# A change to a kernel

A Trainium2 kernel in raw Bass for eight cores. Each change is traced through the code before it is run; then its result is given, and at the end why.

## The inputs

From the reference program:

~~~python
kernel_name = 'mk_seq_preln_d1_jaxref_2048_915ad6'
~~~

The reference program's inputs, by name, type and shape, before any split over the cores:

~~~text
L0_attn_hidden_states: float32 [4, 2048, 2048]
L0_attn_qkv_w: float32 [6144, 2048]
L0_attn_out_w: float32 [2048, 2048]
L0_attn_gate_w: float32 [2048, 2048]
L0_attn_norm_w: float32 [2048]
L0_ffn_Wr: float32 [2048, 7]
L0_ffn_br: float32 [7]
L0_ffn_gate_bias: float32 [7]
L0_ffn_Wup: float32 [7, 2048, 2048]
L0_ffn_bup: float32 [7, 2048]
L0_ffn_Wgate: float32 [7, 2048, 2048]
L0_ffn_bgate: float32 [7, 2048]
L0_ffn_Wdown: float32 [7, 2048, 2048]
L0_ffn_bdown: float32 [7, 2048]
L0_ffn_Wsu: float32 [2048, 2048]
L0_ffn_bsu: float32 [2048]
L0_ffn_Wsg: float32 [2048, 2048]
L0_ffn_bsg: float32 [2048]
L0_ffn_Wsd: float32 [2048, 2048]
L0_ffn_bsd: float32 [2048]
~~~

## The kernel

This version passes the check below. Parts that the changes do not touch are left out, as marked.

~~~python
import contextlib
import itertools
import numpy as np
import concourse.bass as bass
import concourse.mybir as mybir
from concourse.bass_utils import run_bass_kernel_spmd
F32 = mybir.dt.float32
BF16 = mybir.dt.bfloat16
I32 = mybir.dt.int32
AF = mybir.ActivationFunctionType
ALU = mybir.AluOpType
H, D, BS, HID, NE = 32, 64, 256, 2048, 7
T = 1024
EPS = 1e-5
_nc_cache = [None]
def _host_consts():
    base = 1.0 / 2.0 ** (8.0 / H)
    rate = base ** (np.arange(H, dtype=np.float64) + 1.0)
    factor = 1.0 - 0.0 / (H - 1 + 1e-05) + 1e-05
    slope = rate * factor
    r1 = np.arange(1, BS + 1, dtype=np.float64)
# ... lines 22 to 24 left out
    qdF = np.zeros((4, 128, 4 * BS), np.float32)
    for hp in range(16):
        for p_ in range(128):
            qdF[hp // 4, p_, (hp % 4) * BS:(hp % 4 + 1) * BS] = qd[2 * hp + p_ // 64]
    t_ = np.arange(T, dtype=np.float64)
    kdP = np.exp(-slope[None, :] * (T - 1 - t_[:, None])).reshape(8, 128, H).transpose(1, 0, 2)
    kdO = np.tile(kd.T.reshape(2, 128, H), (4, 1, 1)).transpose(1, 0, 2)
    dist = np.arange(BS)[None, :] - np.arange(BS)[:, None]
    ddT = np.zeros((4, 128, 8, 384), np.float64)
# ... lines 34 to 37 left out
    bdv = np.zeros((128, 16), np.float32)
    for ghp in range(16):
        bdv[0:64, ghp] = bd[2 * ghp]
        bdv[64:128, ghp] = bd[2 * ghp + 1]
# ... lines 42 to 58 stand in the diff
        return _nc_cache[0]
    import ml_dtypes
    qdF_h, kdP_h, kdO_h, ddT_h, bdv_h = _host_consts()
    nc = bass.Bass("TRN2", target_bir_lowering=False, dynamic_dma_scratch_size=8192)
    def din(name, shape):
        return nc.dram_tensor("i_" + name, shape, F32, kind="ExternalInput").ap()
# ... lines 65 to 73 left out
    wup_h = din("wup", [NE, 16, 128, 2048])
    wgt_h = din("wgt", [NE, 16, 128, 2048])
    wdn_h = din("wdn", [NE, 4, 4, 128, 2048])
# ... lines 77 to 86 left out
    br_h = din("br", [128, 56])
    gb_h = din("gb", [128, 56])
    y_h = nc.dram_tensor("y", [T, HID], F32, kind="ExternalOutput").ap()
    ident_f_h = nc.inline_tensor(np.eye(128, dtype=np.float32), "identf_inl").ap()
    ident_b_h = nc.inline_tensor(np.eye(128, dtype=ml_dtypes.bfloat16), "identb_inl").ap()
    onesb_h = nc.inline_tensor(np.ones((128, 1), dtype=ml_dtypes.bfloat16), "onesb_inl").ap()
    _bsel = np.zeros((33, 128), dtype=ml_dtypes.bfloat16)
    _bsel[0, :] = 1.0
    _bsel[32, :] = 1.0
# ... lines 96 to 105 stand in the diff
    kdO_hh = nc.inline_tensor(kdO_h, "kdO_inl").ap()
    ddT_hh = nc.inline_tensor(ddT_h.astype(ml_dtypes.bfloat16), "ddT_inl").ap()
    bdv_hh = nc.inline_tensor(bdv_h, "bdv_inl").ap()
    stack = contextlib.ExitStack()
    def sb(name, shp, dt):
        return stack.enter_context(nc.sbuf_tensor(name, shp, dt))
    def psum(name, shp, dt=F32):
        return stack.enter_context(nc.psum_tensor(name, shp, dt))
    def sem(name):
        return stack.enter_context(nc.semaphore(name))
    ident_f = sb("ident_f", [128, 128], F32)
# ... lines 117 to 120 left out
    bgtP = sb("bgtP", [128, 112], F32)
    bsuP = sb("bsuP", [128, 16], F32)
# ... lines 123 to 133 stand in the diff
    R1 = sb("R1", [128, 16384], BF16)
    R2 = sb("R2", [128, 16384], BF16)
# ... lines 136 to 139 left out
    PC = psum("PC", [128, 512])
# ... lines 141 to 145 left out
    PSUM = {"PA": PA, "PC": PC, "PD": PD, "PE": PE_, "PT": PT,
            "PA0": PA[:, 0:512], "PA1": PA[:, 512:1024], "U0": PD[:, 0:512], "U1": PD[:, 512:1024],
            "U2": PE_[:, 0:512], "U3": PE_[:, 512:1024]}
    SAME = {"PA": ("PA0", "PA1"), "PA0": ("PA",), "PA1": ("PA",), "PD": ("U0", "U1"), "PE": ("U2", "U3"),
# ... lines 150 to 171 left out
    xg = xn + [sb(f"xg{i}", [128, 2048], BF16) for i in range(2, 4)]
    ssd = sb("ssd", [128, 8], F32)
    rms8 = sb("rms8", [128, 8], F32)
    rt = sb("rt", [128, 56 * 10], F32)
    sel = sb("sel", [128, 56], BF16)
    rv = sb("rv", [128, 96], F32)
# ... lines 178 to 185 stand in the diff
    probsTb = sb("probsTb", [7, 1024], BF16)
    with contextlib.ExitStack() as resid:
# ... lines 188 to 190 left out
    with contextlib.ExitStack() as experts:
        R4 = experts.enter_context(nc.sbuf_tensor("R4", [128, 16384], BF16))
    with contextlib.ExitStack() as final:
        yb = [final.enter_context(nc.sbuf_tensor(f"yb{i}", [128, 512], F32)) for i in range(4)]
# ... lines 195 to 200 stand in the diff
    kp = [group[0][0], group[0][2]]
    vp = [group[0][1], group[0][3]]
# ... lines 203 to 209 left out
    full = {b: sem("full_" + b) for b in PSUM}
    freed = {b: sem("freed_" + b) for b in PSUM}
    const_in = sem("const_in")
    x_in = [sem(f"x_in{i}") for i in range(4)]
    slot_in = [sem(f"slot_in{i}") for i in range(len(SLOT))]
# ... lines 215 to 230 stand in the diff
    fin_in = [sem(f"fin_in{i}") for i in range(4)]
    yb_step = sem("yb_step")
# ... lines 233 to 244 left out
    v_rt = sem("v_rt")
# ... lines 246 to 252 left out
    lno_sd = sem("lno_sd")
    lno_step = sem("lno_step")
# ... lines 255 to 261 stand in the diff
    slabs = []
    for n in range(4):
# ... lines 264 to 272 left out
    slabs += [(key, src, j % 10 if j % 10 < 2 else j % 10 + 8) for j, (key, src) in enumerate(own)]
    slabs += [(("gate", m), wg_h[m], (m + 2) % 6) for m in range(16)]
# ... lines 275 to 291 stand in the diff
    slab_src = {}
    prior = {}
# ... lines 294 to 300 left out
        in_slot[i] = key
# ... lines 302 to 308 stand in the diff
    OB = ["U0", "U1", "U2", "U3"]
# ... lines 310 to 321 left out
    def wait_full(eng, key):
        bank, n = use[key]
        eng.wait_ge(full[bank], n)
        return PSUM[bank]
    def wait_freed(eng, key):
        bank, n = use[key]
        eng.wait_ge(freed[bank], n)
    def tensor_program(t):
        rot = [0]
        seen = {}
        def begin(bank, key):
            for other in (bank,) + SAME[bank]:
                if nth[other] > seen.get(other, 0):
                    t.wait_ge(freed[other], nth[other])
                    seen[other] = nth[other]
            nth[bank] += 1
            use[key] = (bank, nth[bank])
            return PSUM[bank]
# ... lines 340 to 343 left out
        def project(key, slab, rhs, ready=None, shapes=None):
# ... lines 345 to 347 left out
            P = begin(bank, key)
            for kc in range(16):
                if ready is not None:
                    ready(kc)
                for hh in range(2):
                    dst = P[:, hh * 512:(hh + 1) * 512]
# ... lines 354 to 359 left out
            m.then_inc(full[bank], 1)
            slab_last[slab] = key
        def token_rows(key, bank, stat, slab4, ready=None, shape=None, bias=None):
            P = begin(bank, key)
# ... lines 364 to 374 left out
            m.then_inc(full[bank], 1)
            for q in range(4):
                slab_last[slab4(q)] = key
        def token_pair(e, n, pair, banks, ready=None):
            P = [begin(bank, ("dn", e, n, i)) for i, bank in zip(pair, banks)]
# ... lines 380 to 387 left out
            for k in range(2):
                m[k].then_inc(full[banks[k]], 1)
            for q in range(4):
                slab_last["dn", e, n, q] = ("dn", e, n, pair[1])
        def transposes(key, src, cols, ident, bank="PT"):
            P = begin(bank, key)
            P = PCb if bank == "PC" else P
            for j, c0 in enumerate(cols):
                m = t.transpose(P[:, j * 128:(j + 1) * 128], src[:, c0:c0 + 128], ident[:, :])
            m.then_inc(full[bank], 1)
        def half_chunk(key, bank, slab, hh):
            w = slab_ready(slab)
            P = begin(bank, key)
# ... lines 401 to 404 left out
            m.then_inc(full[bank], 1)
# ... lines 406 to 417 left out
        def prefix_states(n):
# ... lines 419 to 427 left out
            m.then_inc(full["PC"], 1)
# ... lines 429 to 442 left out
        def scores(n, i):
# ... lines 444 to 459 left out
            m.then_inc(full["PA"], 1)
        def mix(n, i):
# ... lines 462 to 472 left out
            for hs in range(2):
# ... lines 474 to 480 left out
                m = t.matmul(PC[b0:b0 + 64, 0:256], S_bf[b0:b0 + 64, (n * 4 + c) * 64:(n * 4 + c + 1) * 64],
                             qqd[b0:b0 + 64, c * 1024 + blk * 256:c * 1024 + (blk + 1) * 256],
                             start=False, stop=True, tile_position=(64, 64) if hs == 1 else None,
                             skip_group_check=True)
# ... lines 485 to 489 left out
            m.then_inc(full["PC"], 1)
# ... lines 491 to 496 left out
        def sum_squares(mc):
# ... lines 498 to 503 left out
            m.then_inc(full["PT"] if mc == 15 else sq_used, 1)
        unit = 0
        for n in range(4):
            for u in range(24):
# ... lines 508 to 515 left out
                if n == 0 and u == 1:
                    t.wait_ge(const_in, CONSTS)
# ... lines 518 to 538 left out
        def logits(tc):
            for h2 in range(2):
                wait_freed(t, ("xnT", tc, h2))
            if tc == 0:
                t.wait_ge(wr_in, 16)
                begin("PC", "logits")
# ... lines 545 to 547 left out
            if tc == 7:
                m.then_inc(full["PC"], 1)
# ... lines 550 to 563 left out
        def gather_T(e, i):
# ... lines 565 to 567 left out
            transposes(("xgT", e, i), xg[b], [((i % 2) * 8 + j) * 128 for j in range(8)], ident_b,
                       "PC" if e == 0 and i % 2 == 1 else "PT")
        for mc in range(ALONE):
            if mc == 2:
                t.wait_ge(v_rt, 13)
                begin("PC", "rank")
                t.matmul(PC[:, 0:56], tri[:, :], sel[:, :], start=True, stop=False, skip_group_check=True)
                for d in range(1, 8):
                    t.matmul(PC[:, d * 7:56], ones[:, :], sel[:, 0:(8 - d) * 7], start=False, stop=(d == 7),
                             skip_group_check=True)
# ... lines 578 to 585 stand in the diff
                        tc = 4 * pa + j
# ... lines 587 to 596 stand in the diff
                    gather_T(0, 8 * (mc - ALONE + 2) + i)
        regs = [t.alloc_register(f"cnt{i}") for i in range(12)]
        one = t.alloc_register("one")
        t.reg_mov(one, 1)
        shapes = [t.shape_register(i) for i in range(10)]
# ... lines 602 to 609 left out
        def u_ready(kc):
            wait_freed(t, ("up", e, kc))
        def g_ready(kc):
# ... lines 613 to 620 stand in the diff
                    project(("gt", NE, k - 16), ("gt", NE, k - 16), R2, su_ready if k == 16 else None)
        DB = ["PA0", "PA1", "PC"]
        PAIR_BANKS = [("PA0", "PA1"), ("U0", "U1"), ("U2", "U3")]
        turn_db = 0
        for e in range(NE):
            X, U = (R3, R4) if e % 2 == 0 else (R4, R3)
            load_counts(e)
            for i in range(16):
# ... lines 629 to 645 stand in the diff
                t.wait_ge(bsd_done, 4)
                wait_freed(t, ("prT", 0))
                wait_freed(t, ("prT", 1))
            t.matmul(P[:, 0:512], bsel[0:33, :], bsd2[0:33, n * 512:(n + 1) * 512], start=False, stop=False)
            return t.matmul(P[:, 0:512], probsTb[0:7, tc * 128:(tc + 1) * 128],
                            bdnS[:, n * 512:(n + 1) * 512], start=False, stop=True)
        t.wait_ge(sg_done, 16)
        for n in range(4):
            for tc in range(8):
                token_rows(("dn", NE, n, tc), DB[turn_db % 3],
                           lambda kc: R1[:, kc * 1024 + tc * 128:kc * 1024 + (tc + 1) * 128],
                           lambda q: ("dn", NE, n, q), None, None, lambda P: down_bias(P, n, tc))
                turn_db += 1
    def vector_program(v):
        X = mybir.AxisListType.X
# ... lines 661 to 667 left out
        def ln_T_copy(i, h2):
            wait_full(v, ("lnT", i, h2))
            v.tensor_copy(eight(R2 if i < 8 else R1, h2, i % 8), chunks8(PT[:, :])).then_inc(freed["PT"], 1)
        v.memset(epsc[:, 0:1], EPS).then_inc(eps_set, 1)
        for i in range(8):
# ... lines 673 to 679 left out
            v.wait_ge(lnp_step, 4 * i + 3)
# ... lines 681 to 688 stand in the diff
            v.bn_aggr(agg, per512).then_inc(lno_stat, 1)
        def own_pair(p):
# ... lines 691 to 694 left out
            v.scalar_tensor_tensor(nbl[:, i:i + 2], mvl[:, 2 * i:2 * i + 4].rearrange("p (a b) -> p a b", b=2)[:, :, 0],
                                   -1.0, rl[:, i:i + 2], ALU.mult, ALU.mult).then_inc(lno_step, 1)
        def keep_state(n):
# ... lines 698 to 701 left out
            m.then_inc(freed["PC"], 1)
# ... lines 703 to 707 left out
        for u in range(64):
            kind, n, tc = prefix_unit(u)
            if kind == "kp":
                wait_freed(v, (kind, n, tc))
                piece = kp[n % 2][:, tc * 512:(tc + 1) * 512].rearrange("p (h d) -> p h d", d=64)
                v.tensor_tensor(piece, piece, kdP[:, tc * 32 + n * 8:tc * 32 + n * 8 + 8].unsqueeze(2)
                                .broadcast_to([128, 8, 64]), ALU.mult).then_inc(kkd_done, 1)
# ... lines 715 to 722 left out
        def decay_queries(n, c):
# ... lines 724 to 729 left out
            v.tensor_tensor(qqd[:, c * 1024:(c + 1) * 1024].rearrange("p (b t) -> p b t", t=256),
                            q_fm[:, c * 1024:(c + 1) * 1024].rearrange("p (b t) -> p b t", t=256),
                            qdF[:, c * 256:(c + 1) * 256].unsqueeze(1).broadcast_to([128, 4, 256]),
                            ALU.mult).then_inc(qqd_done, 1)
        def mask(n, i):
# ... lines 735 to 740 left out
            v.tensor_tensor(awT[i % 2][:, :].rearrange("p (a b) -> p a b", b=384),
                            PA[:, :].rearrange("p (a b) -> p a b", b=512)[:, :, 0:384],
                            ddT[:, c * 768:(c + 1) * 768].rearrange("p (a b) -> p a b", b=384),
                            ALU.mult).then_inc(freed["PA"], 1)
        def update_state(n, i):
            ch = n * 4 + i % 4
            v.wait_ge(io_read, 12 * n + i + 1)
            for b0 in (0, 64):
                S64 = S_sb[b0:b0 + 64, ch * 64:(ch + 1) * 64]
                m = v.scalar_tensor_tensor(S64, S64, bdv[b0:b0 + 64, ch:ch + 1],
                                           PC[b0:b0 + 64, 256 + b0:320 + b0], ALU.mult, ALU.add)
            m.then_inc(freed["PC"], 1)
# ... lines 753 to 765 left out
        for n in range(4):
            for u in range(24):
                if n == 0 and u == 1:
                    keep_state(3)
                if u in (10, 12, 14, 16):
                    mc = (u - 10) // 2
                    wait_full(v, ("kT", n, mc))
                    if n == 0 and mc == 0:
                        v.wait_ge(const_in, CONSTS)
                    v.tensor_tensor(
# ... lines 776 to 779 left out
                        .unsqueeze(3).broadcast_to([128, 8, 2, 64]), ALU.mult).then_inc(freed["PT"], 1)
                if n >= 1:
                    attend(n - 1, u)
        for u in range(32):
            if u % 2 == 1:
# ... lines 785 to 789 left out
                v.scalar_tensor_tensor(R3c, R3c, nwP[:, mc:mc + 1], sig[mc % 2], ALU.mult, ALU.mult
# ... lines 791 to 794 left out
        def chunk_T(key, dst, h2, t0):
# ... lines 796 to 801 stand in the diff
        for n in range(4):
            for tc in range(8):
                piece = x2[:, tc * 2048 + n * 512:tc * 2048 + (n + 1) * 512]
                P = wait_full(v, ("out", n, tc))
                v.scalar_tensor_tensor(piece, P[:, 0:512], rms8[:, tc:tc + 1], piece, ALU.mult, ALU.add
                                       ).then_inc(freed[use["out", n, tc][0]], 1)
# ... lines 808 to 810 left out
                if n == 3:
# ... lines 812 to 820 left out
                    v.scalar_tensor_tensor(mv[:, tc * 4 + 3:tc * 4 + 4], m0, -1.0, r0,
                                           ALU.mult, ALU.mult).then_inc(st2, 1)
# ... lines 823 to 825 left out
        def tile56(i):
# ... lines 827 to 836 stand in the diff
        v.tensor_tensor(BG, G, gbB[:, :], ALU.add).then_inc(v_rt, 1)
        v.wait_ge(v_rt, 1)
        v.reduce_max(rv[:, 0:8], per_expert(BG), axis=X).then_inc(v_rt, 1)
        v.wait_ge(v_rt, 2)
        v.tensor_tensor(per_expert(TA), per_expert(BG), per_token(0), ALU.is_equal).then_inc(v_rt, 1)
        v.wait_ge(v_rt, 3)
        v.tensor_tensor(TB, TA, rev, ALU.mult).then_inc(v_rt, 1)
        v.wait_ge(v_rt, 4)
        v.reduce_max(rv[:, 8:16], per_expert(TB), axis=X).then_inc(v_rt, 1)
        v.wait_ge(v_rt, 5)
        v.tensor_tensor(per_expert(O1), per_expert(rev), per_token(1), ALU.is_equal).then_inc(v_rt, 1)
        v.wait_ge(v_rt, 6)
        v.scalar_tensor_tensor(BG2, O1, -1e30, BG, ALU.mult, ALU.add).then_inc(v_rt, 1)
        v.wait_ge(v_rt, 7)
        v.reduce_max(rv[:, 16:24], per_expert(BG2), axis=X).then_inc(v_rt, 1)
        v.wait_ge(v_rt, 8)
        v.tensor_tensor(per_expert(TA), per_expert(BG2), per_token(2), ALU.is_equal).then_inc(v_rt, 1)
        v.wait_ge(v_rt, 9)
        v.tensor_tensor(TB, TA, rev, ALU.mult).then_inc(v_rt, 1)
        v.wait_ge(v_rt, 10)
        v.reduce_max(rv[:, 24:32], per_expert(TB), axis=X).then_inc(v_rt, 1)
        v.wait_ge(v_rt, 11)
        v.tensor_tensor(per_expert(O2), per_expert(rev), per_token(3), ALU.is_equal).then_inc(v_rt, 1)
        v.wait_ge(v_rt, 12)
        v.tensor_tensor(sel[:, :], O1, O2, ALU.add).then_inc(v_rt, 1)
        v.tensor_tensor(TA, G, O1, ALU.mult).then_inc(v_rt, 1)
        v.wait_ge(v_rt, 14)
        v.reduce_sum(rv[:, 32:40], per_expert(TA), axis=X).then_inc(v_rt, 1)
        v.tensor_tensor(TB, G, O2, ALU.mult).then_inc(v_rt, 1)
        v.wait_ge(v_rt, 16)
        v.reduce_sum(rv[:, 40:48], per_expert(TB), axis=X).then_inc(v_rt, 1)
# ... lines 868 to 898 stand in the diff
        v.tensor_scalar(nC, nC, 0.0, 128.0, ALU.max, ALU.min).then_inc(v_rt, 1)
        v.tensor_scalar(nE[:, :, 2:10], nE[:, :, 2:10], 511.0, 1.0, ALU.mult, ALU.add).then_inc(v_rt, 1)
        v.wait_ge(v_rt, 32)
        v.reduce_sum(nE[:, :, 0:2], nF[0:1, 96:152].rearrange("o (e h c) -> o e h c", h=2, c=4), axis=X).then_inc(v_rt, 1)
        v.wait_ge(v_rt, 33)
# ... lines 904 to 927 stand in the diff
                    v.tensor_tensor(R1c, R1c, R2[:, (k - 16) * 1024:(k - 15) * 1024], ALU.mult).then_inc(sg_done, 1)
        for i in range(16):
# ... lines 930 to 941 stand in the diff
                    if e or n:
                        v.wait_ge(eo_out[i], 16 * (4 * e + n))
                    v.tensor_copy(eoS[i][:, :], P[:, 0:512]).then_inc(freed[use["dn", e, n, i][0]], 1)
# ... lines 945 to 952 left out
                                        ).then_inc(bsd_done, 1)
# ... lines 954 to 960 stand in the diff
            if j >= 4:
                v.wait_ge(y_out[k], 16 * (j // 4))
            v.scalar_tensor_tensor(yb[k][:, :], ep[0][k][:, :], rv[:, 56 + tc:57 + tc], x2p[k][:, :],
                                   ALU.mult, ALU.add).then_inc(yb_step, 1)
            v.wait_ge(yb_step, 2 * j + 1)
            v.scalar_tensor_tensor(yb[k][:, :], ep[1][k][:, :], rv[:, 64 + tc:65 + tc], yb[k][:, :],
                                   ALU.mult, ALU.add).then_inc(yb_step, 1)
            v.wait_ge(yb_step, 2 * j + 2)
            P = wait_full(v, ("dn", NE, n, tc))
            v.tensor_tensor(yb[k][:, :], yb[k][:, :], P[:, 0:512], ALU.add).then_inc(freed[use["dn", NE, n, tc][0]], 1)
    def scalar_program(a):
        def evict(key, dst, func, **kw):
            P = wait_full(a, key)
            a.activation(dst, P[:, :], func, **kw).then_inc(freed[use[key][0]], 1)
# ... lines 975 to 979 left out
        def ln_T_copy(i):
            wait_full(a, ("lnT", i, 1))
            a.activation(eight(R2, 1, i), chunks8(PCb), AF.Identity).then_inc(freed["PC"], 1)
# ... lines 983 to 1003 left out
        def attend(n, u):
            for i in events_at(u):
                if i >= 1:
                    wait_full(a, ("io", n, i - 1))
                    blk, ch = (i - 1) // 4, n * 4 + (i - 1) % 4
                    a.activation(R3[:, ch * 1024 + blk * 256:ch * 1024 + (blk + 1) * 256], PC[:, 0:256],
                                 AF.Identity).then_inc(io_read if blk < 3 else freed["PC"], 1)
# ... lines 1011 to 1036 left out
        a.activation(ssd[:, :], PTf[:, 0:8], AF.Sqrt, scale=1.0 / 2048.0, bias=epsc[:, 0:1]
                     ).then_inc(freed["PT"], 1)
        def xn_evict(tc):
            wait_full(a, ("xnT", tc, 1))
            a.activation(eight(R1, 1, tc), PT[:, :].rearrange("p (a f) -> p a f", f=128),
                         AF.Identity).then_inc(freed["PT"], 1)
        for tc in range(8):
# ... lines 1044 to 1046 left out
            if tc >= 2:
                a.wait_ge(xn_out[tc % 2], 16 * (tc // 2))
# ... lines 1049 to 1054 left out
        def gated(e, dst, mc):
            evict(("gt", e, mc), dst[:, mc * 1024:(mc + 1) * 1024], AF.Silu,
                  bias=bgtP[:, e * 16 + mc:e * 16 + mc + 1] if e < NE else bsgP[:, mc:mc + 1])
# ... lines 1058 to 1065 stand in the diff
                    gated(NE, R1, k - 16)
        for mc in range(ALONE):
            upped(NE, R2, mc)
            if mc == 3:
                a.wait_ge(v_rt, 18)
                a.activation(rv[:, 56:64], rv[:, 48:56], AF.Sigmoid).then_inc(a_rt, 1)
                a.activation(rv[:, 64:72], rv[:, 48:56], AF.Sigmoid, scale=-1.0).then_inc(a_rt, 1)
        a.wait_ge(x2_out, 128)
        for e in range(NE):
# ... lines 1075 to 1095 stand in the diff
                wait_full(g, ("xgT", e, 2 * (i - 4) + 1))
            elif e > 0:
# ... lines 1098 to 1104 stand in the diff
        def scatters(e, n):
            for i in itertools.chain(*PAIRS):
                wait_freed(g, ("dn", e, n, i))
                g.indirect_dma_start(out=eo_d[n],
                                     out_offset=bass.IndirectOffsetOnAxis(ap=dstI[:, e * 8 + i:e * 8 + i + 1], axis=0),
                                     in_=eoS[i][:, :], in_offset=None,
                                     bounds_check=last_pair, oob_is_err=False).then_inc(eo_out[i], 16)
# ... lines 1112 to 1128 left out
        for j, (key, _) in enumerate(tail):
            if j == 6:
                g.wait_ge(x2_out, 128)
# ... lines 1132 to 1149 stand in the diff
                continue
            if p[0] == "gt" and p[1] < NE - 1 and p[2] == 0:
                for i in range(4):
                    gather(p[1] + 1, i)
            if p[0] == "dn" and p[3] == 0:
# ... lines 1155 to 1159 left out
                if p[1] < NE - 1 and p[2] < 2:
                    gather(p[1] + 1, 2 * p[2] + 4)
                    gather(p[1] + 1, 2 * p[2] + 5)
            load_slab(key)
    def store_y(s, j):
        n, tc = j // 8, j % 8
        wait_freed(s, ("dn", NE, n, tc))
        s.dma_start(out=y_h[tc * 128:(tc + 1) * 128, n * 512:(n + 1) * 512], in_=yb[j % 4][:, :]
                    ).then_inc(y_out[j % 4], 16)
    def sync_program(s):
# ... lines 1170 to 1176 left out
        for i in range(1, 4):
            load_x(i)
# ... lines 1179 to 1186 stand in the diff
            s.dma_start(out=dst[:, :], in_=src).then_inc(const_in, 16)
        for i in range(12, 16):
# ... lines 1189 to 1198 left out
        for tc in range(8):
            wait_freed(s, ("out", 3, tc))
# ... lines 1201 to 1208 stand in the diff
        for i in range(8):
            s.wait_ge(eo_out[i], 16 * 4 * NE)
        s.wait_ge(x2_out, 128)
# ... lines 1212 to 1237 left out
def _prep_host(inputs):
    def tile_w(Wt):
        K, M = Wt.shape
        return np.ascontiguousarray(
            Wt.reshape(16, 128, M // 128, 128).transpose(2, 1, 0, 3).reshape(M // 128, 128, 2048),
            dtype=np.float32)
    def row_w(Wt):
        return np.ascontiguousarray(
            Wt.reshape(4, 4, 128, 4, 512).transpose(3, 0, 2, 1, 4).reshape(4, 4, 128, 2048), dtype=np.float32)
    def col_pack(v):
        return np.ascontiguousarray(np.asarray(v, np.float32).reshape(16, 128).T)
    qkv = np.asarray(inputs["L0_attn_qkv_w"], np.float32).reshape(H, 3, D, HID)
# ... lines 1250 to 1254 left out
    com["wg"] = tile_w(np.ascontiguousarray(np.asarray(inputs["L0_attn_gate_w"], np.float32).T))
    com["wo"] = row_w(np.asarray(inputs["L0_attn_out_w"], np.float32).T)
    Wr = np.asarray(inputs["L0_ffn_Wr"], np.float32)
# ... lines 1258 to 1277 left out
def kernel(**inputs):
# ... lines 1279 to 1281 left out
    zeros = np.zeros((T, HID), np.float32)
# ... lines 1283 to 1295 left out
~~~

## The check

Each version is built for the chip and then run in the instruction-level simulator with its race detector on. The run must end, and the outputs must be finite and agree with the reference within bounds. A version can fail by a data race, a semaphore race, a deadlock, NaN or inf, wrong values, a read of memory that it has not written, or a refusal by the build. The simulator fills memory that was never written with NaN and refuses most reads of bytes that still belong to an earlier tile.

## Change 1, to the kernel above

~~~diff
--- before.py
+++ after.py
@@ -42,17 +42,15 @@
     return (qdF, np.ascontiguousarray(kdP.reshape(128, 256), dtype=np.float32),
             np.ascontiguousarray(kdO.reshape(128, 256), dtype=np.float32), ddT.reshape(4, 128, 3072), bdv)
 def _route_consts():
-    rc = np.zeros((128, 140), np.float32)
+    rc = np.zeros((128, 129), np.float32)
     for tc in range(8):
         for e in range(NE):
             rc[:, tc * 7 + e] = NE - e
-            rc[:, 56 + tc * 7 + e] = e * 1024
+            rc[:, 56 + tc * 7 + e] = tc
     for j in range(8):
-        rc[:, 132 + j] = 128.0 * (2 * (j % 4) + j // 4)
-    p_ = np.arange(128)
-    for tc in range(8):
-        rc[:, 116 + tc] = tc * 128 + p_
-        rc[:, 124 + tc] = 1024 + tc * 128 + p_
+        rc[:, 112 + j] = 128.0 * (2 * (j % 4) + j // 4)
+        rc[:, 120 + j] = 2 * (j % 4) + j // 4
+    rc[:, 128] = np.arange(128)
     return rc
 def build_nc():
     if _nc_cache[0] is not None:
@@ -96,10 +94,10 @@
     bsel_h = nc.inline_tensor(_bsel, "bsel_inl").ap()
     tri_h = nc.inline_tensor(np.triu(np.ones((128, 128)), 1).astype(ml_dtypes.bfloat16), "tri_inl").ap()
     ones_h = nc.inline_tensor(np.ones((128, 128), dtype=ml_dtypes.bfloat16), "ones_inl").ap()
+    iota1_h = nc.inline_tensor(np.tile(np.arange(1, 129), (128, 1)).astype(ml_dtypes.bfloat16), "iota1_inl").ap()
     rc_h = nc.inline_tensor(_route_consts(), "rc_inl").ap()
     x2_d = nc.dram_tensor("x2_d", [T, HID], F32).ap()
     xn_d = nc.dram_tensor("xn_d", [T, HID], BF16).ap()
-    tab_d = nc.dram_tensor("tab_d", [NE * 1024, 1], F32).ap()
     eo_d = [nc.dram_tensor(f"eo_d{n}", [2 * T, 512], F32).ap() for n in range(4)]
     qdF_hh = nc.inline_tensor(qdF_h, "qdF_inl").ap()
     kdP_hh = nc.inline_tensor(kdP_h, "kdP_inl").ap()
@@ -123,11 +121,11 @@
     bsgP = sb("bsgP", [128, 16], F32)
     brB = sb("brB", [128, 56], F32)
     gbB = sb("gbB", [128, 56], F32)
-    rc = sb("rc", [128, 140], F32)
+    rc = sb("rc", [128, 129], F32)
     tri = sb("tri", [128, 128], BF16)
     ones = sb("ones", [128, 128], BF16)
     bsel = sb("bsel", [33, 128], BF16)
-    tabL = sb("tabL", [56, 128], F32)
+    iota1 = sb("iota1", [128, 128], BF16)
     nF = sb("nF", [1, 152], F32)
     wrS = sb("wrS", [128, 112], BF16)
     epsc = sb("epsc", [128, 1], F32)
@@ -178,8 +176,9 @@
     st = sb("st", [128, 192], F32)
     mv = sb("mv", [128, 32], F32)
     sd = sb("sd", [128, 8], F32)
-    idx = sb("idx", [128, 16], I32)
-    idxb = [sb(f"idxb{i}", [128, 16], I32) for i in range(3)]
+    rank_i = [sb(f"rank_i{i}", [128, 56], I32) for i in range(3)]
+    rank_f = [sb(f"rank_f{i}", [128, 56], F32) for i in range(3)]
+    rank_q = sb("rank_q", [128, 56], BF16)
     nI = sb("nI", [1, 84], I32)
     dstI = sb("dstI", [128, 56], I32)
     tokI = sb("tokI", [128, 56], I32)
@@ -195,6 +194,8 @@
         x2p = [final.enter_context(nc.sbuf_tensor(f"x2p{i}", [128, 512], F32)) for i in range(4)]
         ep = [[final.enter_context(nc.sbuf_tensor(f"ep{j}_{i}", [128, 512], F32)) for i in range(4)]
               for j in range(2)]
+    placeL = [xg[2][:, i * 1024:i * 1024 + 896] for i in range(2)]
+    placeV = xg[3][:, 0:1344]
     SLOT = ring + slot26 + slot6 + [R2[:, i * 2048:(i + 1) * 2048] for i in range(8)]
     SLOT += [qqd[:, 0:2048], qqd[:, 2048:4096]]
     SLOT += [group[1][2 + i // 2][:, (i % 2) * 2048:(i % 2 + 1) * 2048] for i in range(4)]
@@ -215,16 +216,14 @@
     x2_in = sem("x2_in")
     x2_out = sem("x2_out")
     xn_out = [sem("xn_out0"), sem("xn_out1")]
-    tab_zero = sem("tab_zero")
     bsd_in = sem("bsd_in")
     bsd_done = sem("bsd_done")
     st2 = sem("st2")
     a_st2 = sem("a_st2")
     xn_done = sem("xn_done")
-    tab_clear = sem("tab_clear")
-    tab_put = sem("tab_put")
-    tab_in = sem("tab_in")
-    tab_idx = sem("tab_idx")
+    nF_clear = sem("nF_clear")
+    place_done = sem("place_done")
+    place_used = sem("place_used")
     xg_zero = sem("xg_zero")
     xg_in = [sem(f"xg_in{i}") for i in range(4)]
     eo_out = [sem(f"eo_out{i}") for i in range(8)]
@@ -255,7 +254,7 @@
     ident_in = sem("ident_in")
     io_read = sem("io_read")
     rms_step = sem("rms_step")
-    ALONE = 13
+    ALONE = 7
     nth = {b: 0 for b in PSUM}
     use = {}
     slab_last = {}
@@ -275,17 +274,23 @@
     slabs += [(("out", n, q), wo_h[n, q], j + 10 if j < 8 else (j - 8 if j < 14 else j - 4))
               for j, (n, q) in enumerate(itertools.product(range(4), range(4)))]
     shared = [(("up", NE, m), wsu_h[m]) for m in range(16)] + [(("gt", NE, m), wsg_h[m]) for m in range(16)]
-    def shared_after(e, stage):
-        k = ALONE + 3 * e + stage
-        return [k] if k < 32 else []
+    SPOTS = [(e, 0, i) for e in range(1, NE) for i in (7, 15)]
+    SPOTS += [(e, 1, i) for e in range(1, NE) for i in (7, 15)]
+    SPOTS += [(e, 2, i) for e in range(1, NE - 1) for i in (1, 3)]
+    SPOTS.sort()
+    def shared_after(e, stage, i):
+        if (e, stage, i) not in SPOTS:
+            return []
+        n, k = 32 - ALONE, SPOTS.index((e, stage, i))
+        return [ALONE + j for j in range(n) if j * len(SPOTS) // n == k]
     tail = shared[:ALONE]
     for e in range(NE):
-        tail += [(("up", e, m), wup_h[e, m]) for m in range(16)]
-        tail += [shared[k] for k in shared_after(e, 0)]
-        tail += [(("gt", e, m), wgt_h[e, m]) for m in range(16)]
-        tail += [shared[k] for k in shared_after(e, 1)]
-        tail += [(("dn", e, n, q), wdn_h[e, n, q]) for n in range(4) for q in range(4)]
-        tail += [shared[k] for k in shared_after(e, 2)]
+        for m in range(16):
+            tail += [(("up", e, m), wup_h[e, m])] + [shared[k] for k in shared_after(e, 0, m)]
+        for m in range(16):
+            tail += [(("gt", e, m), wgt_h[e, m])] + [shared[k] for k in shared_after(e, 1, m)]
+        for n in range(4):
+            tail += [(("dn", e, n, q), wdn_h[e, n, q]) for q in range(4)] + [shared[k] for k in shared_after(e, 2, n)]
     tail += [(("dn", NE, n, q), wsd_h[n, q]) for n in range(4) for q in range(4)]
     slabs += [(key, src, j % 10) for j, (key, src) in enumerate(tail)]
     slot_of = {}
@@ -302,7 +307,7 @@
     PAIRS = [(0, 7), (4, 3), (1, 6), (5, 2)]
     consts = [(kdO, kdO_hh), (bdv, bdv_hh), (ident_f, ident_f_h), (onesb, onesb_h),
               (nwP, nwP_h), (bupP, bupP_h), (bgtP, bgtP_h), (bsuP, bsuP_h), (bsgP, bsgP_h),
-              (brB, br_h), (gbB, gb_h), (rc, rc_h), (tri, tri_h), (ones, ones_h), (bsel, bsel_h)]
+              (brB, br_h), (gbB, gb_h), (rc, rc_h), (iota1, iota1_h), (tri, tri_h), (ones, ones_h), (bsel, bsel_h)]
     CONSTS = 16 * len(consts)
     PROJ = ["PD", "PE"]
     PB = ["U0", "U1", "U2", "U3", "PA0", "PA1"]
@@ -578,8 +583,18 @@
                 for d in range(8):
                     m = t.matmul(PC[:, 64:71], ones[:, :], sel[:, d * 7:(d + 1) * 7], start=(d == 0), stop=(d == 7))
                 m.then_inc(full["PC"], 1)
-            if mc == 5:
-                t.wait_ge(v_rt, 38)
+            if mc == 4:
+                t.wait_ge(v_rt, 28)
+                begin("PC", "tab")
+                for tc in range(8):
+                    t.wait_ge(place_done, tc + 1)
+                    for e in range(NE):
+                        m = t.matmul(PC[:, e * 24:(e + 1) * 24], placeL[tc % 2][:, e * 128:(e + 1) * 128],
+                                     placeV[:, (tc * 7 + e) * 24:(tc * 7 + e + 1) * 24],
+                                     start=(tc == 0 and e == 0), stop=(tc == 7), skip_group_check=True)
+                    m.then_inc(place_used if tc < 7 else full["PC"], 1)
+            if mc == 6:
+                t.wait_ge(v_rt, 44)
                 for pa in range(2):
                     P = begin(("PA0", "PA1")[pa], ("prT", pa))
                     for j in range(4):
@@ -587,10 +602,6 @@
                         m = t.transpose(P[0:7, j * 128:(j + 1) * 128], rt[:, 7 * 56 + tc * 7:7 * 56 + (tc + 1) * 7],
                                         ident_f[:, :])
                     m.then_inc(full[("PA0", "PA1")[pa]], 1)
-            if mc == 10:
-                t.wait_ge(tab_in, 16)
-                begin("PC", "tab")
-                t.transpose(PC[:, 0:56], tabL[0:56, :], ident_f[0:56, 0:56]).then_inc(full["PC"], 1)
             project(("up", NE, mc), ("up", NE, mc), R1)
             if mc >= ALONE - 2:
                 for i in range(8):
@@ -613,8 +624,8 @@
             t.wait_ge(g_done, 16 * e + kc + 1)
         def su_ready(kc):
             wait_freed(t, ("up", NE, kc))
-        def beside(e, stage):
-            for k in shared_after(e, stage):
+        def beside(e, stage, i):
+            for k in shared_after(e, stage, i):
                 if k < 16:
                     project(("up", NE, k), ("up", NE, k), R1)
                 else:
@@ -629,17 +640,17 @@
                 wait_freed(t, ("xgT", e, i))
             for mc in range(16):
                 project(("up", e, mc), ("up", e, mc), X, None, shapes[0:2])
-            beside(e, 0)
+                beside(e, 0, mc)
             for mc in range(16):
                 project(("gt", e, mc), ("gt", e, mc), U, u_ready if mc == 0 else None, shapes[0:2])
-            beside(e, 1)
+                beside(e, 1, mc)
             for n in range(4):
                 for p, pair in enumerate(PAIRS):
                     token_pair(e, n, pair, PAIR_BANKS[turn_db % 3], g_ready if n == 0 and p == 0 else None)
                     turn_db += 1
                     if e < NE - 1:
                         gather_T(e + 1, n * 4 + p)
-            beside(e, 2)
+                beside(e, 2, n)
         def down_bias(P, n, tc):
             if n == 0 and tc == 0:
                 t.wait_ge(bdn_in, 16)
@@ -681,8 +692,7 @@
             v.scalar_tensor_tensor(nbl[:, i:i + 1], mvl[:, 2 * i:2 * i + 1], -1.0, rl[:, i:i + 1],
                                    ALU.mult, ALU.mult).then_inc(lnp_step, 1)
         ln_T_copy(7, 0)
-        v.memset(tabL[:, :], 8192.0).then_inc(tab_clear, 1)
-        v.memset(nF[:, :], 1.0).then_inc(tab_clear, 1)
+        v.memset(nF[:, :], 1.0).then_inc(nF_clear, 1)
         def own_stats(i):
             agg, per512 = ln_stats(i, lno_stat)
             v.wait_ge(lno_stat, 2 * (i - 8) + 1)
@@ -796,6 +806,8 @@
             wait_full(v, key)
             bank = use[key][0]
             v.tensor_copy(eight(dst, h2, t0), chunks8(PCb if bank == "PC" else PT[:, :])).then_inc(freed[bank], 1)
+        for i in range(2, 4):
+            v.memset(xg[i][:, :], 0.0).then_inc(xg_zero, 1)
         v.wait_ge(x2_in, 128)
         v.wait_ge(rms_step, 1)
         k2 = 0
@@ -827,10 +839,12 @@
             return rt[:, i * 56:(i + 1) * 56]
         def per_expert(ap):
             return ap.rearrange("p (a e) -> p a e", e=7)
+        def per8(ap):
+            return ap.rearrange("p (e j) -> p e j", j=8)
         def per_token(i):
             return rv[:, i * 8:(i + 1) * 8].unsqueeze(2).broadcast_to([128, 8, 7])
         G, BG, TA, TB, O1, O2, RK, PRB, BG2 = [tile56(i) for i in range(9)]
-        rev, base = rc[:, 0:56], rc[:, 56:112]
+        rev, tile_no = rc[:, 0:56], rc[:, 56:112]
         wait_full(v, "logits")
         v.tensor_tensor(G, PC[:, 0:56], brB[:, :], ALU.add).then_inc(freed["PC"], 1)
         wait_freed(v, "logits")
@@ -868,31 +882,38 @@
         v.wait_ge(v_rt, 17)
         v.tensor_sub(rv[:, 48:56], rv[:, 32:40], rv[:, 40:48]).then_inc(v_rt, 1)
         wait_full(v, "rank")
-        v.tensor_tensor(RK, PC[:, 0:56], base, ALU.add).then_inc(v_rt, 1)
+        v.tensor_copy(rank_i[0][:, :], PC[:, 0:56]).then_inc(v_rt, 1)
         v.tensor_copy(nF[0:1, 84:91], PC[0:1, 64:71]).then_inc(freed["PC"], 1)
         v.wait_ge(v_rt, 19)
-        v.tensor_tensor(TA, RK, O1, ALU.mult).then_inc(v_rt, 1)
-        v.wait_ge(v_rt, 20)
-        v.reduce_sum(rv[:, 72:80], per_expert(TA), axis=X).then_inc(v_rt, 1)
-        v.tensor_tensor(TB, RK, O2, ALU.mult).then_inc(v_rt, 1)
-        v.wait_ge(v_rt, 22)
-        v.reduce_sum(rv[:, 80:88], per_expert(TB), axis=X).then_inc(v_rt, 1)
-        v.wait_ge(v_rt, 23)
-        v.tensor_copy(idxb[0][:, :], rv[:, 72:88]).then_inc(v_rt, 1)
+        v.tensor_scalar(rank_i[1][:, :], rank_i[0][:, :], 127, None, ALU.bitwise_and).then_inc(v_rt, 1)
+        v.tensor_scalar(rank_i[2][:, :], rank_i[0][:, :], 7, None, ALU.logical_shift_right).then_inc(v_rt, 1)
+        v.wait_ge(v_rt, 21)
+        v.tensor_copy(rank_f[0][:, :], rank_i[1][:, :]).then_inc(v_rt, 1)
+        v.tensor_copy(rank_f[1][:, :], rank_i[2][:, :]).then_inc(v_rt, 1)
+        v.scalar_tensor_tensor(rank_f[2][:, :], O2, 8.0, tile_no, ALU.mult, ALU.add).then_inc(v_rt, 1)
         v.wait_ge(v_rt, 24)
-        v.tensor_scalar(idxb[1][:, :], idxb[0][:, :], 0x80, 2, ALU.bitwise_and, ALU.logical_shift_left).then_inc(v_rt, 1)
-        v.tensor_scalar(idxb[2][:, :], idxb[0][:, :], 1, 0x180, ALU.logical_shift_right, ALU.bitwise_and).then_inc(v_rt, 1)
+        v.scalar_tensor_tensor(rank_q[:, :], rank_f[0][:, :], 1.0, sel[:, :], ALU.add, ALU.mult).then_inc(v_rt, 1)
+        pV = placeV.rearrange("p (c k) -> p c k", k=24)
+        v.wait_ge(xg_zero, 2)
+        v.tensor_tensor(pV[:, :, 16:24], rank_f[1][:, :].unsqueeze(2).broadcast_to([128, 56, 8]),
+                        rc[:, 120:128].unsqueeze(1).broadcast_to([128, 56, 8]), ALU.is_equal).then_inc(v_rt, 1)
         v.wait_ge(v_rt, 26)
-        v.tensor_tensor(idxb[1][:, :], idxb[1][:, :], idxb[2][:, :], ALU.bitwise_or).then_inc(v_rt, 1)
-        v.wait_ge(v_rt, 27)
-        v.scalar_tensor_tensor(idx[:, :], idxb[0][:, :], 0x1C7F, idxb[1][:, :], ALU.bitwise_and, ALU.bitwise_or
-                               ).then_inc(v_rt, 1)
+        v.tensor_scalar(pV[:, :, 0:8], pV[:, :, 16:24], rc[:, 128:129], None, ALU.mult).then_inc(v_rt, 1)
+        v.tensor_tensor(pV[:, :, 8:16], pV[:, :, 16:24], rank_f[2][:, :].unsqueeze(2).broadcast_to([128, 56, 8]),
+                        ALU.mult).then_inc(v_rt, 1)
+        for tc in range(8):
+            if tc >= 2:
+                v.wait_ge(place_used, tc - 1)
+            v.tensor_tensor(placeL[tc % 2].rearrange("p (e q) -> p e q", q=128),
+                            iota1[:, :].unsqueeze(1).broadcast_to([128, 7, 128]),
+                            rank_q[:, tc * 7:(tc + 1) * 7].unsqueeze(2).broadcast_to([128, 7, 128]),
+                            ALU.is_equal).then_inc(place_done, 1)
         nE = nF[0:1, 0:84].rearrange("o (e c) -> o e c", c=12)
         nC = nF[0:1, 96:152].rearrange("o (e c) -> o e c", c=8)
         nT = nF[0:1, 84:91].unsqueeze(2).broadcast_to([1, 7, 8])
-        first = rc[0:1, 132:140].unsqueeze(1).broadcast_to([1, 7, 8])
+        first = rc[0:1, 112:120].unsqueeze(1).broadcast_to([1, 7, 8])
         wait_freed(v, "rank")
-        v.wait_ge(tab_clear, 2)
+        v.wait_ge(nF_clear, 1)
         v.tensor_tensor(nC, nT, first, ALU.subtract).then_inc(v_rt, 1)
         v.tensor_tensor(nE[:, :, 2:10], nT, first, ALU.is_gt).then_inc(v_rt, 1)
         v.wait_ge(v_rt, 30)
@@ -904,24 +925,32 @@
         v.tensor_scalar(nE[:, :, 0:2], nE[:, :, 0:2], 1.0, None, ALU.max).then_inc(v_rt, 1)
         v.wait_ge(v_rt, 34)
         v.tensor_copy(nI[0:1, :], nF[0:1, 0:84]).then_inc(v_rt, 1)
+        wait_full(v, "tab")
+        tabs = PC[:, 0:168].rearrange("p (e k) -> p e k", k=24)
+        v.tensor_copy(per8(BG2), tabs[:, :, 0:8]).then_inc(v_rt, 1)
+        v.tensor_scalar(per8(TB), tabs[:, :, 16:24], -8192.0, 8192.0, ALU.mult, ALU.add).then_inc(v_rt, 1)
+        v.wait_ge(v_rt, 36)
+        v.scalar_tensor_tensor(per8(TA), tabs[:, :, 8:16], 128.0, per8(BG2), ALU.mult, ALU.add).then_inc(freed["PC"], 1)
+        v.wait_ge(v_rt, 37)
+        wait_freed(v, "tab")
+        v.tensor_tensor(TA, TA, TB, ALU.add).then_inc(v_rt, 1)
+        v.wait_ge(v_rt, 38)
+        v.tensor_copy(dstI[:, :], TA).then_inc(v_rt, 1)
+        v.tensor_scalar(TB, TA, 1024.0, -1024.0, ALU.is_ge, ALU.mult).then_inc(v_rt, 1)
+        v.wait_ge(v_rt, 40)
+        v.tensor_tensor(tokI[:, :], TB, TA, ALU.add).then_inc(v_rt, 1)
         v.wait_ge(a_rt, 2)
         v.tensor_tensor(per_expert(PRB), per_expert(O1), per_token(7), ALU.mult).then_inc(v_rt, 1)
+        v.wait_ge(v_rt, 41)
         v.tensor_tensor(per_expert(TA), per_expert(O2), per_token(8), ALU.mult).then_inc(v_rt, 1)
-        v.wait_ge(v_rt, 37)
+        v.wait_ge(v_rt, 43)
         v.tensor_tensor(PRB, PRB, TA, ALU.add).then_inc(v_rt, 1)
-        v.wait_ge(x2_out, 128)
-        for i in range(2, 4):
-            v.memset(xg[i][:, :], 0.0).then_inc(xg_zero, 1)
         for pa in range(2):
             P = wait_full(v, ("prT", pa))
             v.tensor_copy(probsTb[0:7, pa * 512:(pa + 1) * 512], P[0:7, 0:512]).then_inc(freed[use["prT", pa][0]], 1)
-        wait_full(v, "tab")
-        v.tensor_copy(dstI[:, :], PC[:, 0:56]).then_inc(tab_idx, 1)
-        v.tensor_scalar(TB, PC[:, 0:56], 1024.0, -1024.0, ALU.is_ge, ALU.mult).then_inc(tab_idx, 1)
-        v.wait_ge(tab_idx, 2)
-        v.tensor_tensor(tokI[:, :], TB, PC[:, 0:56], ALU.add).then_inc(freed["PC"], 1)
-        def beside(e, stage):
-            for k in shared_after(e, stage):
+        v.wait_ge(x2_out, 128)
+        def beside(e, stage, i):
+            for k in shared_after(e, stage, i):
                 if k >= 16:
                     R1c = R1[:, (k - 16) * 1024:(k - 15) * 1024]
                     wait_freed(v, ("gt", NE, k - 16))
@@ -930,12 +959,13 @@
             chunk_T(("xgT", 0, i), R3, i % 2, i // 2)
         for e in range(NE):
             X_, U = (R3, R4) if e % 2 == 0 else (R4, R3)
-            beside(e, 0)
+            for mc in range(16):
+                beside(e, 0, mc)
             for mc in range(16):
                 Gc = X_[:, mc * 1024:(mc + 1) * 1024]
                 wait_freed(v, ("gt", e, mc))
                 v.tensor_tensor(Gc, Gc, U[:, mc * 1024:(mc + 1) * 1024], ALU.mult).then_inc(g_done, 1)
-            beside(e, 1)
+                beside(e, 1, mc)
             for n in range(4):
                 for j, i in enumerate(itertools.chain(*PAIRS)):
                     P = wait_full(v, ("dn", e, n, i))
@@ -954,7 +984,7 @@
                     if e < NE - 1 and j % 2 == 1:
                         k = n * 4 + j // 2
                         chunk_T(("xgT", e + 1, k), U, k % 2, k // 2)
-            beside(e, 2)
+                beside(e, 2, n)
         for j, (n, tc) in enumerate(itertools.product(range(4), range(8))):
             k = j % 4
             v.wait_ge(fin_in[k], 48 * (j // 4 + 1))
@@ -1058,8 +1088,8 @@
         def upped(e, dst, mc):
             evict(("up", e, mc), dst[:, mc * 1024:(mc + 1) * 1024], AF.Identity,
                   bias=bupP[:, e * 16 + mc:e * 16 + mc + 1] if e < NE else bsuP[:, mc:mc + 1])
-        def beside(e, stage):
-            for k in shared_after(e, stage):
+        def beside(e, stage, i):
+            for k in shared_after(e, stage, i):
                 if k < 16:
                     upped(NE, R2, k)
                 else:
@@ -1075,21 +1105,21 @@
             X_, U = (R3, R4) if e % 2 == 0 else (R4, R3)
             for mc in range(16):
                 upped(e, U, mc)
-            beside(e, 0)
+                beside(e, 0, mc)
             for mc in range(16):
                 gated(e, X_, mc)
-            beside(e, 1)
-            beside(e, 2)
+                beside(e, 1, mc)
+            for n in range(4):
+                beside(e, 2, n)
     def gpsimd_program(g):
         def load_slab(key):
             i = slot_of[key]
             if prior[key] is not None:
                 wait_full(g, slab_last[prior[key]])
             g.dma_start(out=SLOT[i][:, :], in_=slab_src[key]).then_inc(slot_in[i], 16)
-        last_row, last_pair, last_place = [g.alloc_register(f"bound{i}") for i in range(3)]
+        last_row, last_pair = [g.alloc_register(f"bound{i}") for i in range(2)]
         g.reg_mov(last_row, T - 1)
         g.reg_mov(last_pair, 2 * T - 1)
-        g.reg_mov(last_place, NE * 1024 - 1)
         def gather(e, i):
             b = i % 4
             if i >= 4:
@@ -1098,7 +1128,9 @@
                 wait_full(g, ("xgT", e - 1, 2 * (i + 4) + 1))
             elif i == 0:
                 g.wait_ge(xg_zero, 2)
-                wait_freed(g, "tab")
+                g.wait_ge(v_rt, 41)
+                g.wait_ge(xn_out[0], 64)
+                g.wait_ge(xn_out[1], 64)
             g.indirect_dma_start(out=xg[b][:, :], out_offset=None, in_=xn_d,
                                  in_offset=bass.IndirectOffsetOnAxis(ap=tokI[:, e * 8 + i:e * 8 + i + 1], axis=0),
                                  bounds_check=last_row, oob_is_err=False).then_inc(xg_in[b], 16)
@@ -1132,18 +1164,9 @@
                 g.wait_ge(xn_out[0], 64)
                 g.wait_ge(xn_out[1], 64)
                 wait_full(g, ("xnT", 7, 1))
-            if j == 10:
-                g.wait_ge(v_rt, 28)
-                g.wait_ge(tab_zero, 16)
-                g.wait_ge(const_in, CONSTS)
-                for c in range(16):
-                    g.indirect_dma_start(out=tab_d,
-                                         out_offset=bass.IndirectOffsetOnAxis(ap=idx[:, c:c + 1], axis=0),
-                                         in_=rc[:, 116 + c:117 + c], in_offset=None,
-                                         bounds_check=last_place, oob_is_err=False).then_inc(tab_put, 16)
-            if j in (20, 22):
+            if j in (ALONE + 7, ALONE + 9):
                 for i in range(4):
-                    gather(0, 2 * (j - 20) + i)
+                    gather(0, 2 * (j - ALONE - 7) + i)
             p = prior[key]
             if p is None:
                 load_slab(key)
@@ -1179,8 +1202,6 @@
         for i in range(4, 8):
             load_x(i)
         s.dma_start(out=kdP[:, :], in_=kdP_hh).then_inc(kdP_in, 16)
-        s.wait_ge(tab_clear, 1)
-        s.dma_start(out=tab_d.rearrange("(r c) o -> r (c o)", c=128), in_=tabL[:, :]).then_inc(tab_zero, 16)
         for i in range(8, 12):
             load_x(i)
         for dst, src in consts:
@@ -1201,8 +1222,6 @@
             s.dma_start(out=x2_d[tc * 128:(tc + 1) * 128, :], in_=x2[:, tc * 2048:(tc + 1) * 2048]).then_inc(x2_out, 16)
             s.wait_ge(xn_done, tc + 1)
             s.dma_start(out=xn_d[tc * 128:(tc + 1) * 128, :], in_=xn[tc % 2][:, :]).then_inc(xn_out[tc % 2], 16)
-        s.wait_ge(tab_put, 256)
-        s.dma_start(out=tabL[:, :], in_=tab_d.rearrange("(r c) o -> r (c o)", c=128)).then_inc(tab_in, 16)
         s.wait_ge(sg_done, 16)
         for i in (0, 32):
             s.dma_start(out=bsdF[i:i + 1, :], in_=bsd_h).then_inc(bsd_in, 16)
~~~

### Trace

1. Hunks in order.
- `_route_consts`: 129 columns; tile numbers in 56:112, `128*t` in 112:120, `t` in 120:128, partition index in 128.
- New `iota1_h`; `tab_d` removed; SBUF `iota1` replaces `tabL`.
- `idx`/`idxb` give way to `rank_i`, `rank_f`, `rank_q`.
- `placeL`, `placeV` are views of `xg[2]`, `xg[3]`.
- Semaphores `nF_clear`, `place_done`, `place_used` replace the `tab_*` ones.
- `ALONE` goes from 13 to 7; `SPOTS` and a three-argument `shared_after`; `tail` rebuilt; `consts` gains `iota1`.
- Tensor: "tab" is now 56 matmuls at `mc == 4` into PC; prT moves to `mc == 6`; the old transpose at 10 goes; `beside` sits inside the loops.
- Vector: memsets of `xg[2]`, `xg[3]` move earlier; new rank chain and table reads.
- Scalar: `beside` inside loops.
- GpSimd: scatter of `idx` removed; gathers wait on `v_rt` 41 and `xn_out`; gather spots at `ALONE + 7`, `ALONE + 9`.
- Sync: `tab_d` loads and stores removed.

2. `v_rt` count. The unchanged part ends at 17 with the second `reduce_sum` into `rv[:, 40:48]`; `tensor_sub` is 18. Then `rank_i[0]` 19, `rank_i[1]` 20, `rank_i[2]` 21, `rank_f[0..2]` 22 to 24, `rank_q` 25, pV 16:24 is 26, the two other pV writes 27 and 28. `nC` 29, `nE` 30, clamp 31, scale 32, `reduce_sum` 33, max 34, `nI` 35. BG2 36, TB 37, TA 38, dstI 39, TB 40, tokI 41, PRB 42, TA 43, PRB 44. The waits 19, 21, 24, 26, 30, 32 to 34, 36 to 38, 40, 41, 43 each cover the named producer. The tensor waits 28 and 44 and the gather wait 41 also match.

3. Table values. Is the column permutation kept? Old: bit 7 moved to bit 9, and bits 8 and 9 down by one, so tile t went to j = 4*(t&1) + t//2. New: column j matches t = 2*(j%4)+j//4, for example j=4 gives 1 and j=1 gives 2. Same map. `rank_q` is (rank & 127)+1 where `sel` is 1, else 0; iota runs 1 to 128, so unselected rows match nothing. Values up to 128 are exact in bf16. The result is 128*(tc+8*O2)+p, plus 8192 where no token sits, which is past both bounds (8192-1024 = 7168 is above 1023). Values agree with the old table.

4. PSUM accumulation of "tab". `start=(tc == 0 and e == 0)` clears the bits of the bank over the four written quadrants; e=1..6 at tc=0 find clear bits and overwrite; tc=1..7 add. The Trainium skill's PSUM page names this idiom for groups on disjoint columns, and the columns here are 24 each, 168 in all, inside the bank. Each Vector read takes one PSUM operand. Legal.

5. `placeL` double buffer. Trips: tc=0 and 1 write without a wait; tc=2 waits `place_used` 1, raised by the last matmul of tc=0; tc=7 waits 6. The tensor side waits `place_done` tc+1. tc=7 raises `full["PC"]` instead, once. No cycle, and no overwrite before the read.

6. Are the `xg` views free for gathers? The first gather waits `v_rt` 41, which comes after `wait_full(v, "tab")`, so all 56 matmuls have read them. Rows that a gather skips keep finite leftovers, in token columns whose scatter goes out of bounds. `xg[0:2]` are the `xn` tiles, guarded by `xn_out` 64 each. Closed for ordering.

7. Slab loads against gathers. At j=14 the loads 0 to 13 are issued, and j=13 needs tail slab 3 used. The gather then needs "tab" at mc=4, before slab 4's project. Satisfiable. At j=16 the gathers 4 to 7 need `("xgT", 0, 1)` and on, from mc=5. That depends on the tensor queue finishing mc=5.

8. Does mc=5 finish? With `ALONE = 7`, `if mc >= ALONE - 2:` is true at mc=5 and mc=6. In the passing version it was true at 11 and 12, long after prT at mc=5. Now the tensor order is: mc=4 "tab"; project 4; project 5; `gather_T(0, 0)` to `gather_T(0, 7)`; then mc=6 `t.wait_ge(v_rt, 44)` and the prT transposes; project 6; `gather_T(0, 8..15)`. So prT is issued after eight gather transposes.

9. Banks of those eight: `"PC" if e == 0 and i % 2 == 1 else "PT"`. i=0 takes PT, i=1 takes PC, i=2 takes PT again. `begin` does `if nth[other] > seen.get(other, 0): t.wait_ge(freed[other], nth[other])`, so i=2 must see PT freed for the use by `("xgT", 0, 0)`.

10. Who frees it? `chunk_T(("xgT", 0, i), R3, i % 2, i // 2)` on Vector, whose copy does `then_inc(freed[bank], 1)`. Its place in the Vector program: after PRB 44 comes `for pa in range(2): P = wait_full(v, ("prT", pa))` with the `probsTb` copy, then `v.wait_ge(x2_out, 128)`, then the `for i in range(16)` of `chunk_T`. Vector thus blocks on `full["PA0"]` for prT 0 before its first `chunk_T`.

11. Could anything else break the circle? prT is issued only at mc=6 on the same tensor queue, behind `gather_T(0, 2)`. No other printed instruction frees xgT uses of PT for e=0, and the scalar engine's printed loops do not read xgT. The engines run their streams in order, so tensor waits for PT from Vector and Vector waits for PA0 from tensor. GpSimd then stalls too: gather 5 at j=16 needs `("xgT", 0, 3)`, never issued. Lines 565 to 567 of `gather_T` are left out, but they precede `transposes` and cannot free a bank.

12. Remaining places. `SPOTS` has 12+12+10 = 34 entries and 25 shared slabs spread over them by `j*34//25`, at most one each, last index 32; `tail`, tensor, vector and scalar use the same `shared_after`. The sigmoid at mc=3 still exists with seven trips, and `a_rt` 2 is met before PRB. The removed `tab_in`, `tab_put`, `tab_zero` waits went with their increments.

13. Weighing: the table arithmetic, counters and buffer reuse close. The moved prT at mc=6 against gathers starting at mc=5 makes a two-engine cycle on every schedule. The forecast is a hang, met at `gather_T(0, 2)`, before any output is written.

Verdict before the run: it deadlocks (chance of passing: 3 in 100).

### Result

The version deadlocked.

~~~text
DeadlockException: Deadlock detected!
simulate(): machine quiescent with 5 timeline(s) still parked — deadlock:
  Core 0: PE waits for DVE, DVE waits for PE.
  Core 0: PE is stuck at I-8582 (EventSemaphore, just before kernel.py:401): freed_PT (Sem115) is 57 and must be >= 58. DVE I-26436 (TensorCopy, kernel.py:808) would add 1, but comes 6 instructions after I-26430, where DVE is stuck; 103 more instructions would add to it.
  Core 0: DVE is stuck at I-26430 (EventSemaphore, just before kernel.py:950): full_PA0 (Sem105) is 15 and must be >= 16. PE I-8643 (Matmult, kernel.py:602) would add 1, but comes 61 instructions after I-8582, where PE is stuck; 48 more instructions would add to it.
  Core 0: ACT is stuck at I-28557 (EventSemaphore, just before kernel.py:1004): full_PD (Sem102) is 3 and must be >= 4. PE I-8682 (Matmult, kernel.py:363) would add 1, but comes 100 instructions after I-8582, where PE is stuck; 124 more instructions would add to it.
  Core 0: PL is stuck at I-29311 (EventSemaphore, just before kernel.py:1134): full_PC (Sem101) is 80 and must be >= 81. PE I-8599 (Matmult, kernel.py:401) would add 1, but comes 17 instructions after I-8582, where PE is stuck; 17 more instructions would add to it.
  Core 0: SP is stuck at I-30702 (EventSemaphore, just before kernel.py:1227): sg_done (Sem199) is 0 and must be >= 16. DVE I-26940 (TensorTensor, kernel.py:957) would add 1, but comes 510 instructions after I-26430, where DVE is stuck; 15 more instructions would add to it.
~~~

## Trying a fix

Steps 8 to 11 found this circle: PE holds at `freed_PT` 57 of 58, DVE at `full_PA0` 15 of 16. A repair must put prT ahead of the first `gather_T`; `mc == 5` does so, after "tab", and leaves Vector's order alone.

~~~diff
--- before.py
+++ after.py
@@ -594,5 +594,5 @@
                                      start=(tc == 0 and e == 0), stop=(tc == 7), skip_group_check=True)
                     m.then_inc(place_used if tc < 7 else full["PC"], 1)
-            if mc == 6:
+            if mc == 5:
                 t.wait_ge(v_rt, 44)
                 for pa in range(2):
~~~

With the transposes ahead of `project` at `mc == 5`, Vector can fill `probsTb` and go on to `chunk_T`. The new earlier wait for `v_rt` 44 needs only "tab" from `mc == 4` and the two sigmoids from `mc == 3`, both already issued. Gathers 4 to 7 then find their xgT counts. The remaining risk is a second fault in the new slab order or expert loops, which the stall kept from running; their orders agree on paper. Chance of passing: 88 in 100.

The patched version passed the check.

The run confirms that the early `prT` cures the stall; the patched version was not run on a chip. The cause's "must put prT ahead of the first `gather_T`" is false: copying `probsTb` after the `chunk_T` calls also breaks the circle. `wait_full(v, "rank")` also precedes `v_rt` 44, but the wait for `v_rt` 28 in front of "tab" already covers it. Given up is the overlap of project 5 with Vector's chain to 44.

## Why change 1 failed

The rule comes from code and message: an in-order stream must not wait for an instruction that its partner issues only behind a wait for that stream's own later work. Here Vector waits for `prT` before its first `chunk_T`, while the tensor queue issues `prT` behind `gather_T(0, 2)`, which waits for that `chunk_T`. A different order of shared banks is harmless where free banks let both streams go on: `gather_T(0, 0)` and `gather_T(0, 1)` did not stall. Before the change, `prT` at mc 5 came ahead of the gathers at mc 11 and 12, and that order protected the same Vector lines. A chip would hang as well; the Trainium skill's page Debugging Trainium Hangs names unsatisfiable semaphore waits as a cause.

The trace in hindsight. The forecast was right. Steps 8 to 10 decided it, and they hold. Step 11's Pool stall fits too: PE I-8599 is 17 instructions after I-8582, likely the last transpose of `("xgT", 0, 3)`, which gather 5 needs. Recounted: `v_rt` ends at 44, `SPOTS` holds 34 entries for 25 slabs, and the last index is 32. Step 11 says that left-out lines of `gather_T` exist and argues past them. The patched version's pass supports the table, counter and buffer closures of steps 2 to 6 in the simulator.

To carry over. When a loop bound that also sets an issue point is shortened, list per engine the order of the blocks that exchange PSUM banks, and check that neither engine waits for an instruction that the other issues only behind a wait for the first engine's later work.
